# A change to a kernel

A Trainium2 kernel in raw Bass. Each change is traced through the code before it is run; then its result is given, and at the end why.

## The inputs

The reference program's inputs, by name, type and shape:

~~~text
x: float32 [6250, 64]
src: int32 [206250]
dst: int32 [206250]
edge_attr_16: float32 [206250, 16]
edge_attr_32: float32 [206250, 32]
L0_gnn_W1: float32 [80, 64]
L0_gnn_b1: float32 [64]
L0_gnn_Wres: float32 [64, 64]
L0_gnn_bres: float32 [64]
L1_gnn_Wq0: float32 [64, 64]
L1_gnn_bq0: float32 [64]
L1_gnn_Wk0: float32 [64, 64]
L1_gnn_bk0: float32 [64]
L1_gnn_Wv0: float32 [64, 64]
L1_gnn_bv0: float32 [64]
L1_gnn_We0: float32 [32, 64]
L1_gnn_Ws0: float32 [64, 64]
L1_gnn_bs0: float32 [64]
L1_gnn_Wq1: float32 [64, 64]
L1_gnn_bq1: float32 [64]
L1_gnn_Wk1: float32 [64, 64]
L1_gnn_bk1: float32 [64]
L1_gnn_Wv1: float32 [64, 64]
L1_gnn_bv1: float32 [64]
L1_gnn_We1: float32 [32, 64]
L1_gnn_Ws1: float32 [64, 64]
L1_gnn_bs1: float32 [64]
L1_gnn_Wq2: float32 [64, 64]
L1_gnn_bq2: float32 [64]
L1_gnn_Wk2: float32 [64, 64]
L1_gnn_bk2: float32 [64]
L1_gnn_Wv2: float32 [64, 64]
L1_gnn_bv2: float32 [64]
L1_gnn_We2: float32 [32, 64]
L1_gnn_Ws2: float32 [64, 64]
L1_gnn_bs2: float32 [64]
L1_gnn_prelu_a: float32 []
~~~

## The kernel

This version passes the check below. Parts that the changes do not touch are left out, as marked.

~~~python
import numpy as np
from contextlib import ExitStack
import concourse.bass as bass
# ... lines 4 to 9 stand in the diff
BIG = 1.0e30
EPS = 1e-5
T = 8
BE = 128 * T
W = 64
class Sizes:
    def __init__(self, n, e):
        self.n = n
        self.e = e
        self.blocks = -(-e // BE)
        self.blocks += self.blocks % 2
        self.tiles = -(-(n + 1 + W) // 128)
        self.nc = self.tiles * 128
        self.idle = n + 1
        self.smax = W + self.blocks + -(-(n + 1) // W) + 3
        assert self.idle + W <= self.nc and self.smax <= 512
class At:
    def __init__(self, i, c):
        self.i, self.c = i, c
    def __add__(self, d):
        return At(self.i, self.c + d)
    def __sub__(self, d):
        return At(self.i, self.c - d)
    @property
    def slot(self):
        return self.c % 3
    def times(self, k, add):
        return self.i * k + (self.c // 3 * k + add)
    def value(self):
        return self.i * 3 + self.c
def gnn_program(nc, z, a):
    ctx = ExitStack()
    with ctx:
        build(nc, z, a, ctx)
def build(nc, z, a, ctx):
    B, NCOL, NT, SM = z.blocks, z.nc, z.tiles, z.smax
    N = z.n
    def sb(name, shape, dt=F32):
        return ctx.enter_context(nc.sbuf_tensor(name, shape, dt))
    def pb(name, shape, dt=F32):
        return ctx.enter_context(nc.psum_tensor(name, shape, dt))
    def sem(name):
        return ctx.enter_context(nc.semaphore(name))
# ... lines 53 to 59 stand in the diff
    bd16 = sb("bd16", [128, T * 64])
    wkvq = sb("wkvq", [65, 3, 192])
    bd32 = sb("bd32", [128, 3, 256])
    wskip = sb("wskip", [65, 3, 64])
# ... lines 64 to 69 stand in the diff
    bf = sb("bf", [128, SM])
    tbl = sb("tbl", [128, 2, SM], I32)
    ntr = sb("ntr", [128, 1], I32)
    fl = sb("fl", [1, 2, B], I32)
    flf = sb("flf", [1, 2, B])
    wi = sb("wi", [1, 2, B], I32)
    pe_ = sb("pe_", [1, 4, B + 1])
    pcol = sb("pcol", [128, 2, 2])
    cmp_ = sb("cmp_", [128, 2, SM])
    dlh = sb("dlh", [128, 2, 128])
    ones = sb("ones", [128, 128])
# ... lines 81 to 125 stand in the diff
    def op(k, f, *waits):
        count[k] += 1
        def run(e):
            for s, v in waits:
                e.wait_ge(s, v)
            f(e).then_inc(done[k], 1)
        queue[k].append(run)
        return done[k], count[k]
    def dma(k, s, n, f, *waits):
        def run(e):
            for q, v in waits:
                e.wait_ge(q, v)
            f(e).then_inc(s, 16)
        queue[k].append(run)
        return s, n
    def last(k):
        return done[k], count[k]
    s_w = sem("s_w")
    nw = [0]
    def load(out, src, k="S"):
        nw[0] += 16
        dma(k, s_w, nw[0], lambda e, out=out, src=src: e.dma_start(out, src))
# ... lines 148 to 151 left out
    x_t = dma("S", s_x, 16, lambda e: e.dma_start(XR[:, :, :], a["x"].rearrange("(t p) c -> p t c", p=128)))
    dma("A", s_fl, 16, lambda e: e.dma_start(fl[:, 0, :], a["dst_first"]))
    fl_t = dma("A", s_fl, 32, lambda e: e.dma_start(fl[:, 1, :], a["dst_last"]))
    zb = op("V", lambda e: e.memset(bd16[:, :], 0.0))
    zb2 = op("V", lambda e: e.memset(bd32[:, :, :], 0.0))
    queue["S"].append(lambda e: e.wait_ge(*zb2))
    load(w1[0:64, :], a["W1"][0:64, :])
    load(w1[64:65, :], row(a["b1"], 1))
# ... lines 160 to 163 left out
    for l in range(3):
        for m, c in enumerate("kvq"):
            load(wkvq[0:64, l, 64 * m:64 * m + 64], a[f"W{c}{l}"])
            load(wkvq[64:65, l, 64 * m:64 * m + 64], row(a[f"b{c}{l}"], 1))
# ... lines 168 to 170 left out
        load(wskip[64:65, l, :], row(a[f"bs{l}"], 1))
    load(pra[:, :], a["prelu"].rearrange("(a m) -> a m", a=1).to_broadcast([64, 1]))
    w_t = (s_w, nw[0])
    op("G", lambda e: e.memset(ident[:, :], 0.0))
    op("G", lambda e: e.memset(cmat[:, :], 0.0))
    op("G", lambda e: e.memset(e0[:, :], 0.0))
    g0 = op("G", lambda e: e.memset(ones[:, :], 1.0))
    op("G", lambda e: e.affine_select(out=ident[:, :], in_=ident[:, :], compare_op=ALU.not_equal, fill=1.0,
                                      base=0, pattern=[[-1, 128]], channel_multiplier=1), g0)
    op("G", lambda e: e.affine_select(out=cmat[:, :], in_=cmat[:, :], compare_op=ALU.not_equal, fill=1.0,
                                      base=-127, pattern=[[128, W]], channel_multiplier=1))
# ... lines 182 to 188 stand in the diff
    v = op("V", lambda e: e.tensor_scalar(wi[:, 1, :], wi[:, 0, :], 6, None, ALU.arith_shift_right), v)
    v = op("V", lambda e: e.memset(pe_[:, :, :], 0.0), v)
    v = op("V", lambda e: e.memset(pe_[:, 3, :], 1.0), v)
    v = op("V", lambda e: e.tensor_copy(pe_[:, 0, 0:B], wi[:, 1, :]), v)
    v = op("V", lambda e: e.tensor_scalar(pe_[:, 0, 0:B], pe_[:, 0, 0:B], 1.0, None, ALU.add), v)
    v = op("V", lambda e: e.tensor_tensor_scan(pe_[:, 1, 1:B + 1], pe_[:, 3, 0:B], pe_[:, 0, 0:B], 0.0,
                                               ALU.mult, ALU.add), v)
    v = op("V", lambda e: e.scalar_tensor_tensor(pe_[:, 2, 0:B], pe_[:, 1, 0:B], -float(W), flf[:, 0, :],
                                                 ALU.mult, ALU.add), v)
    v = op("V", lambda e: e.tensor_tensor(pe_[:, 0, 0:B - 1], pe_[:, 2, 1:B], pe_[:, 2, 0:B - 1], ALU.subtract), v)
    v = op("V", lambda e: e.memset(pe_[:, 0, B - 1:B], 0.0), v)
    HB = B // 2
    for k in range(2):
        op("P", lambda e, k=k: e.matmul(pQ[0:HB, k:k + 1], pe_[:, 1, 1 + k:B + 1:2], ones[0:1, 0:1],
                                        start=True, stop=True), v, g_t)
        op("P", lambda e, k=k: e.matmul(pQ[0:HB, 2 + k:3 + k], pe_[:, 0, k:B:2], ones[0:1, 0:1],
                                        start=True, stop=True))
    p = op("P", lambda e: e.matmul(pQ[:, 4:5], ones[0:1, :], flf[:, 0, 0:1], start=True, stop=True))
    v = op("V", lambda e: e.tensor_copy(pcol[0:HB, :, :], pQ[0:HB, 0:4].rearrange("p (a b) -> p a b", a=2)), p)
    f0 = sb("f0", [128, 1])
    op("V", lambda e: e.tensor_copy(f0[:, :], pQ[:, 4:5]))
    for k in range(2):
        op("V", lambda e, k=k: e.tensor_scalar(cmp_[0:HB, k, :], iof[0:HB, :], pcol[0:HB, 0, k:k + 1], None,
                                               ALU.is_ge), v)
        v2 = op("V", lambda e, k=k: e.tensor_scalar(dlh[0:HB, k, :], ones[0:HB, :], pcol[0:HB, 1, k:k + 1], None,
                                                    ALU.mult))
    for k in range(2):
        op("P", lambda e, k=k: e.matmul(pS[:, 0:SM], ones[0:HB, :], cmp_[0:HB, k, :],
                                        start=k == 0, stop=k == 1), v2)
    for k in range(2):
        p = op("P", lambda e, k=k: e.matmul(pG[:, 0:SM], dlh[0:HB, k, :], cmp_[0:HB, k, :],
                                            start=k == 0, stop=k == 1))
    idle = float(z.idle)
    v = op("V", lambda e: e.scalar_tensor_tensor(bf[:, :], iof[:, :], float(W), pG[:, 0:SM], ALU.mult, ALU.add), p)
    v = op("V", lambda e: e.tensor_scalar(bf[:, :], bf[:, :], f0[:, 0:1], idle, ALU.add, ALU.min), v)
    v3 = op("V", lambda e: e.tensor_scalar(cmp_[:, 0, :], pS[:, 0:SM], float(B), idle, ALU.is_ge, ALU.mult), v)
# ... lines 225 to 247 stand in the diff
        s = op("A", lambda e: e.activation(st[:, 2, :], st[:, 1, :], ACT.Sqrt), v)
# ... lines 249 to 255 stand in the diff
            for j in range(m):
                w = [v, g_t] if c < 2 else [evs[c - 2]]
                pt = op("P", lambda e, c=c, j=j: e.transpose(bank[c % 2][0:64, 128 * j:128 * j + 128],
                                                             WK[:, 4 * c + j, :], ident[:, :]), *w)
            evs.append(op("A", lambda e, c=c, m=m: e.activation(
                hT[0:64, 512 * c:512 * c + 128 * m], bank[c % 2][0:64, 0:128 * m], ACT.Relu), pt))
# ... lines 262 to 270 stand in the diff
            for j in range(m):
                w = [evs[c // 2]] + ([free[c - 2]] if c >= 2 else [w_t])
                pt = op("P", lambda e, c=c, j=j: e.matmul(
# ... lines 274 to 293 stand in the diff
            n = min(512, NCOL - 512 * c)
            sl = slice(512 * c, 512 * c + n)
            wc = slice(0, n)
            buf = fbuf[:, 0, 0:n]
            buf2 = fbuf[:, 1, 0:n]
# ... lines 299 to 309 stand in the diff
            if kind == "mean":
                v = op("V", lambda e, buf=buf, sl=sl: e.tensor_scalar(hT[0:64, sl], buf, 0.0, None, ALU.max), v)
            elif kind == "mid":
                v = op("V", lambda e, buf=buf, buf2=buf2: e.tensor_scalar(buf2, buf, 0.0, pra[:, 0:1], ALU.min,
                                                                         ALU.mult), v)
                v = op("V", lambda e, buf=buf, buf2=buf2, sl=sl: e.scalar_tensor_tensor(
                    hT[0:64, sl], buf, 0.0, buf2, ALU.max, ALU.add), v)
            else:
                v = op("V", lambda e, buf=buf, sl=sl: e.tensor_copy(hT[0:64, sl], buf), v)
            op("V", lambda e, sl=sl: e.memset(acc[:, sl], 0.0))
            evs.append(v)
        return evs
    def add_rows(evs):
        bank = [pE[0], pE[1]]
        out = []
        for c in range(-(-NT // 8)):
            m = min(8, NT - 8 * c)
            for j in range(m):
                t = 8 * c + j
                w = [evs[t // 4]] + ([out[c - 2]] if c >= 2 else [])
                pt = op("P", lambda e, c=c, j=j, t=t: e.transpose(bank[c % 2][:, 64 * j:64 * j + 64],
                                                                  hT[0:64, 128 * t:128 * t + 128],
                                                                  ident[0:64, 0:64]), *w)
            out.append(op("V", lambda e, c=c, m=m: e.tensor_tensor(
                XR[:, 8 * c:8 * c + m, :], XR[:, 8 * c:8 * c + m, :],
                bank[c % 2][:, 0:64 * m].rearrange("p (t c) -> p t c", t=m), ALU.add), pt))
        return out
    spare = sem("spare")
    def edge_pass(name, kind, l, heads, start, qtab, kvtab, eat, ready):
# ... lines 339 to 360 stand in the diff
        s_g = [sem(f"{name}_g{u}") for u in range(3)]
        stage = {k: {o[2:]: o[0] for o in order[k]} for k in order}
        pos = {k: {o[2:]: n for n, o in enumerate(order[k])} for k in order}
# ... lines 364 to 371 stand in the diff
            e.sem_inc(spare, 1)
        def ge16(e, sems, per, s):
            e.wait_ge(sems[s.slot], s.times(16 * per, 16 * per))
        def v_O(e, s):
            u = s.slot
            ge16(e, s_i, 1, s)
            after(e, "P", "agg7", s - 3)
            return e.scalar_tensor_tensor(
                O[u][:, :, :], sdn[u][:, T:2 * T].unsqueeze(2).to_broadcast([128, T, W]),
                bf[:, bass.ds(s.value(), 1)],
                iof[:, 0:W].unsqueeze(1).to_broadcast([128, T, W]), ALU.subtract, ALU.is_equal)
# ... lines 383 to 389 stand in the diff
            if isinstance(s.i, int) and s.i == 0 and s.c == 0:
                return e.memset(cont[u][:, :], 0.0)
            return e.tensor_scalar(cont[u][:, :], sdn[before][:, 2 * T - 1:2 * T],
                                   bf[:, bass.ds(s.value(), 1)], None, ALU.is_equal)
        def v_kj(e, s):
            u = s.slot
            ge16(e, s_g, T, s)
            after(e, "P", "e1", s)
            after(e, "V", "alpha", s - 1)
            return e.tensor_tensor(kj[:, :, :], G[u][:, :, 0:64],
                                   pE[u][:, :].rearrange("p (j c) -> p j c", c=64), ALU.add)
        def v_vj(e, s):
            u = s.slot
            return e.tensor_tensor(vj[u][:, :, :], G[u][:, :, 64:128],
# ... lines 404 to 410 stand in the diff
            after(e, "V", "prod", s)
            return e.tensor_reduce(al[u][:, 0:H * T].rearrange("p (h j) -> p j h", h=H),
                                   kj[:, :, :].rearrange("p j (h c) -> p j h c", h=H), AX.X, ALU.add)
# ... lines 414 to 469 stand in the diff
            else:
# ... lines 471 to 478 stand in the diff
            if att:
                after(e, "V", "vj", s - 3)
                return e.matmul(pE[u][:, 0:256], ea[u][:, 0:128], bd32[:, l, :], start=True, stop=True)
            after(e, "A", "relu", s - 3)
            return e.matmul(pE[u][:, :], ea[u][:, 0:128], bd16[:, :], start=True, stop=False)
        def p_e1(e, s):
            u = s.slot
            return e.matmul(pE[u][:, 256:512], ea[u][:, 128:256], bd32[:, l, :], start=True, stop=True)
# ... lines 487 to 505 stand in the diff
            hold(e)
            return e.transpose(pAT[0:H * T, :], al[u][:, 0:H * T], ident[:, :])
        def p_Fb(e, s):
            after(e, "V", "scan", s)
            hold(e)
            return e.transpose(pFb[:, 0:H * T], Fs[0:H * T, :], ident[0:H * T, 0:H * T])
        def p_Mn(e, s, j):
# ... lines 513 to 526 stand in the diff
            if j == 0:
                if att:
                    after(e, "V", "vals", s)
                else:
# ... lines 531 to 581 stand in the diff
                    table[k][part](e, s, int(o[2 + len(part):])).then_inc(prog[k], 1)
# ... lines 583 to 589 stand in the diff
                    e.wait_ge(*w)
# ... lines 591 to 612 stand in the diff
                after(e, "A", "tb", s - 3)
                for h in range(2):
                    e.dma_start(dr[u][T * h:T * h + T, :],
                                a["dr"][bass.ds(b, 1)].rearrange("a p c -> (a p) c")).then_inc(s_l[u], 16)
        def sync(e):
            for w in ready:
# ... lines 619 to 626 stand in the diff
            ge16(e, s_i, 1, s)
            hold(e)
            after(e, "V", "vj", s - 3)
            hold(e)
            for j in range(T):
                e.indirect_dma_start(G[u][:, j, :], None, kvtab,
                                     bass.IndirectOffsetOnAxis(ap=sdn[u][:, j:j + 1], axis=0)).then_inc(s_g[u], 16)
        def pool(e):
            for w in ready:
# ... lines 636 to 643 stand in the diff
        queue["S"].append(sync)
# ... lines 645 to 662 stand in the diff
    o1 = dma("S", s_o, 16, lambda e: e.dma_start(
        a["out"][0:128 * full, :].rearrange("(t p) c -> p t c", p=128), XR[:, 0:full, :]), out[-1])
    if N % 128:
        o1 = dma("S", s_o, 32, lambda e: e.dma_start(a["out"][128 * full:N, :], XR[0:N % 128, full, :]))
    queue["S"].append(lambda e: e.wait_ge(*o1))
    block = ctx.enter_context(nc.Block())
    @block.sync
    def _(e):
        for f in queue["S"]:
            f(e)
    @block.gpsimd
    def _(e):
        for f in queue["G"]:
            f(e)
    @block.scalar
    def _(e):
        for f in queue["A"]:
# ... lines 680 to 685 left out
    def _(e):
        for f in queue["P"]:
            f(e)
def layout(x, src, dst, edge_attr_16, edge_attr_32, z):
# ... lines 690 to 695 left out
    s[:z.e] = src
# ... lines 697 to 702 left out
    out["sdn"] = np.ascontiguousarray(np.concatenate([s3, d3, nx], axis=1).transpose(0, 2, 1))
# ... lines 704 to 716 left out
def arrays_of(inputs, z):
    out = layout(*(np.asarray(inputs[k]) for k in ("x", "src", "dst", "edge_attr_16", "edge_attr_32")), z)
# ... lines 719 to 725 left out
def kernel(**inputs):
    import concourse.bacc as bacc
    from concourse.bass_utils import run_bass_kernel_spmd
    z = Sizes(inputs["x"].shape[0], inputs["src"].shape[0])
    arrays = arrays_of(inputs, z)
    nc = bacc.Bacc("TRN2", target_bir_lowering=False, num_devices=1)
    a = {k: nc.dram_tensor(f"in_{k}", v.shape, mybir.dt.from_np(v.dtype), kind="ExternalInput").ap()
         for k, v in arrays.items()}
    a["out"] = nc.dram_tensor("out_0", (z.n, 64), F32, kind="ExternalOutput").ap()
# ... lines 735 to 737 left out
~~~

## The check

Each version is built for the chip and then run in the instruction-level simulator with its race detector on. The run must end, and the outputs must be finite and agree with the reference within bounds. A version can fail by a data race, a semaphore race, a deadlock, NaN or inf, wrong values, a read of memory that it has not written, or a refusal by the build. The simulator fills memory that was never written with NaN and refuses most reads of bytes that still belong to an earlier tile.

## Change 1, to the kernel above

~~~diff
--- before.py
+++ after.py
@@ -4,6 +4,7 @@
 from concourse import mybir
 F32 = mybir.dt.float32
 I32 = mybir.dt.int32
+BF16 = mybir.dt.bfloat16
 ALU = mybir.AluOpType
 ACT = mybir.ActivationFunctionType
 AX = mybir.AxisListType
@@ -53,7 +54,8 @@
     XR = sb("XR", [128, NT, 64])
     WK = sb("WK", [128, NT, 64])
     hT = sb("hT", [65, NCOL])
-    acc = sb("acc", [128, NCOL])
+    acc = sb("acc", [66, NCOL])
+    SQ = sb("SQ", [128, NT, 64])
     st = sb("st", [128, 4, NT])
     w1 = sb("w1", [65, 64])
     wr = sb("wr", [65, 64])
@@ -64,6 +66,9 @@
     pra = sb("pra", [64, 1])
     ident = sb("ident", [128, 128])
     cmat = sb("cmat", [128, W])
+    cmb = sb("cmb", [128, W], BF16)
+    idb = sb("idb", [128, 128], BF16)
+    sel = sb("sel", [66, 2, 64])
     e0 = sb("e0", [64, 1])
     ioi = sb("ioi", [128, SM], I32)
     iof = sb("iof", [128, SM])
@@ -81,45 +86,52 @@
     n3 = sb("n3", [1, 2, SM])
     fbuf = sb("fbuf", [64, 2, 512])
     stg = sb("stg", [128, 2, 4, 192])
+    stq = sb("stq", [128, 2, 4, 192], BF16)
+    rq = sb("rq", [128, 4, 64])
     G = [sb(f"G{u}", [128, T, 128]) for u in range(3)]
     sdn = [sb(f"sdn{u}", [128, 3 * T], I32) for u in range(3)]
     ea = [sb(f"ea{u}", [128, 256]) for u in range(3)]
     dr = [sb(f"dr{u}", [16, 128], I32) for u in range(3)]
-    qw = [sb(f"qw{u}", [W, 64]) for u in range(3)]
+    qw = [sb(f"qw{u}", [W, 192], BF16) for u in range(3)]
     O = [sb(f"O{u}", [128, T, W]) for u in range(3)]
-    OTs = [sb(f"OTs{u}", [W, T, 128]) for u in range(3)]
+    Ob = [sb(f"Ob{u}", [128, T, W], BF16) for u in range(3)]
+    OTs = [sb(f"OTs{u}", [W, T, 128], BF16) for u in range(3)]
     kj = sb("kj", [128, T, 64])
     vj = [sb(f"vj{u}", [128, T, 64]) for u in range(3)]
-    vals = [sb(f"vals{u}", [128, T, 128]) for u in range(3)]
+    vals = [sb(f"vals{u}", [128, T, 66]) for u in range(3)]
     al = [sb(f"al{u}", [128, 2 * T]) for u in range(3)]
     tb = [sb(f"tb{u}", [16, 128]) for u in range(3)]
-    flg = sb("flg", [16, 128])
+    flg = [sb(f"flg{u}", [16, 128]) for u in range(3)]
     Fs = sb("Fs", [16, 128])
-    fw = [sb(f"fw{u}", [128, T, 4]) for u in range(3)]
+    fw = [sb(f"fw{u}", [128, T, 8], BF16) for u in range(3)]
     cont = [sb(f"cont{u}", [128, 1]) for u in range(3)]
-    cr = sb("cr", [128, 4])
+    cr = sb("cr", [128, 8], BF16)
+    fm = sb("fm", [128, T, 2])
     pbm = sb("pbm", [W, T + 1])
     X = sb("X", [W, 2, T + 1])
-    Mm = sb("Mm", [W, 4])
+    Mm = sb("Mm", [W, 2])
+    Mb = sb("Mb", [W, 8], BF16)
+    X1 = sb("X1", [W, 2, T + 1])
+    d1 = sb("d1", [128, T, 2])
     df = sb("df", [W, 2])
-    fb = sb("fb", [W, 128])
+    fb = sb("fb", [W, 66])
     dd = sb("dd", [128, T, 2])
     pE = [pb(f"pE{u}", [128, T * 64]) for u in range(3)]
-    pOT = pb("pOT", [W, T * 128])
+    pOT = pb("pOT", [W, T * 128], BF16)
+    pY = pb("pY", [128, 512])
     pQ = pb("pQ", [128, 512])
-    pY = pOT[:, 0:512]
     pS = pb("pS", [128, 512])
     pG = pb("pG", [128, 512])
     pAT = pS[0:16, 0:128]
     pFb = pS[:, 128:144]
-    pMn = pS[0:W, 160:160 + 4 * (T + 1)]
-    pMe = pS[:, 200:200 + 4 * T]
-    pFac = pG[:, 64:65]
-    def dram(name, shape):
-        return nc.dram_tensor(name, shape, F32, kind="Internal").ap()
-    PT = dram("PT", [NCOL, 64])
+    pMn = pS[0:W, 160:160 + 5 * (T + 1)]
+    pMe = pS[:, 256:256 + 5 * T]
+    pFac = pG[0:66, 64:65]
+    def dram(name, shape, dt=F32):
+        return nc.dram_tensor(name, shape, dt, kind="Internal").ap()
+    PT = dram("PT", [NCOL, 192], BF16)
     KV = [dram(f"KV{l}", [NCOL, 128]) for l in range(3)]
-    QT = [dram(f"QT{l}", [NCOL, 64]) for l in range(3)]
+    QT = [dram(f"QT{l}", [NCOL, 192], BF16) for l in range(3)]
     queue = {k: [] for k in "VAPGS"}
     done = {k: sem(f"done_{k}") for k in "VAPG"}
     count = dict.fromkeys("VAPG", 0)
@@ -182,7 +194,17 @@
     op("G", lambda e: e.affine_select(out=e0[:, :], in_=e0[:, :], compare_op=ALU.not_equal, fill=1.0,
                                       base=0, pattern=[[1, 1]], channel_multiplier=1))
     op("G", lambda e: e.iota(ioi[:, :], pattern=[[1, SM]], base=0, channel_multiplier=0))
+    op("G", lambda e: e.memset(sel[:, :, :], 1.0))
+    gs = last("G")
+    op("G", lambda e: e.affine_select(out=sel[:, 0, :], in_=sel[:, 0, :], compare_op=ALU.is_equal, fill=0.0,
+                                      base=-64, pattern=[[0, 64]], channel_multiplier=1), gs)
+    op("G", lambda e: e.affine_select(out=sel[:, 1, :].rearrange("p (a b) -> p a b", a=2),
+                                      in_=sel[:, 1, :].rearrange("p (a b) -> p a b", a=2),
+                                      compare_op=ALU.is_equal, fill=0.0,
+                                      base=-64, pattern=[[-1, 2], [0, 32]], channel_multiplier=1), gs)
     g_t = last("G")
+    op("V", lambda e: e.tensor_copy(cmb[:, :], cmat[:, :]), g_t)
+    op("V", lambda e: e.tensor_copy(idb[:, :], ident[:, :]), g_t)
     io_t = op("V", lambda e: e.tensor_copy(iof[:, :], ioi[:, :]), g_t)
     op("V", lambda e: e.tensor_copy(flf[:, :, :], fl[:, :, :]), fl_t)
     v = op("V", lambda e: e.tensor_tensor(wi[:, 0, :], fl[:, 1, :], fl[:, 0, :], ALU.subtract))
@@ -225,23 +247,23 @@
     v = op("V", lambda e: e.tensor_tensor(bf[:, :], bf[:, :], cmp_[:, 0, :], ALU.max), v3)
     op("V", lambda e: e.tensor_copy(tbl[:, 1, :], bf[:, :]), v)
     op("V", lambda e: e.tensor_scalar(tbl[:, 0, :], pS[:, 0:SM], float(B - 1), None, ALU.min))
-    v = op("V", lambda e: e.tensor_scalar(n3[:, 0, :], iof[0:1, :], 3.0, 2.0, ALU.mult, ALU.add))
+    v = op("V", lambda e: e.tensor_scalar(n3[:, 0, :], iof[0:1, :], 3.0, 3.0, ALU.mult, ALU.add))
     v = op("V", lambda e: e.tensor_scalar(n3[:, 0, :], n3[:, 0, :], pe_[:, 1, B:B + 1], None, ALU.is_le), v)
     v = op("V", lambda e: e.tensor_reduce(n3[:, 1, 0:1], n3[:, 0, :], AX.X, ALU.add), v)
     t_t = op("V", lambda e: e.tensor_copy(ntr[0:1, :], n3[:, 1, 0:1]), v)
     op("V", lambda e: e.memset(hT[64:65, :], 1.0))
     op("V", lambda e: e.memset(pMe, 0.0))
-    op("V", lambda e: e.memset(flg[:, :], 0.0))
     op("V", lambda e: e.memset(acc[:, :], 0.0))
     for u in range(3):
-        op("V", lambda e, u=u: e.memset(vals[u][:, :, 64:128], 1.0))
+        op("V", lambda e, u=u: e.memset(flg[u][:, :], 0.0))
+        op("V", lambda e, u=u: e.memset(vals[u][:, :, 64:66], 1.0))
     def norm_rows(xt):
         bank = [pQ, pY]
         v = op("V", lambda e: e.tensor_reduce(st[:, 0, :], XR[:, :, :], AX.X, ALU.add), xt)
         v = op("V", lambda e: e.tensor_scalar(st[:, 0, :], st[:, 0, :], 1.0 / 64, None, ALU.mult), v)
         v = op("V", lambda e: e.tensor_tensor(WK[:, :, :], XR[:, :, :], st[:, 0, :].unsqueeze(2).to_broadcast(
             [128, NT, 64]), ALU.subtract), v)
-        sq = acc[:, 0:NT * 64].rearrange("p (t c) -> p t c", c=64)
+        sq = SQ[:, :, :]
         v = op("V", lambda e: e.tensor_tensor(sq, WK[:, :, :], WK[:, :, :], ALU.mult), v)
         v = op("V", lambda e: e.tensor_reduce(st[:, 1, :], sq, AX.X, ALU.add), v)
         v = op("V", lambda e: e.tensor_scalar(st[:, 1, :], st[:, 1, :], 1.0 / 64, EPS, ALU.mult, ALU.add), v)
@@ -249,7 +271,6 @@
         v = op("V", lambda e: e.reciprocal(st[:, 3, :], st[:, 2, :]), s)
         v = op("V", lambda e: e.tensor_tensor(WK[:, :, :], WK[:, :, :], st[:, 3, :].unsqueeze(2).to_broadcast(
             [128, NT, 64]), ALU.mult), v)
-        op("V", lambda e: e.memset(acc[:, 0:NT * 64], 0.0))
         evs = []
         for c in range(-(-NT // 4)):
             m = min(4, NT - 4 * c)
@@ -262,9 +283,10 @@
         return evs
     s_t = [sem(f"s_t{l}") for l in range(2)]
     nt = [0, 0]
-    def tables(evs, lhs_n, weights, outs):
+    def tables(evs, lhs_n, weights, kv, qt):
         bank = [pE[0], pE[1]]
-        free = []
+        free, qs = [], []
+        nt0 = nt[0]
         for c in range(-(-NT // 2)):
             m = min(2, NT - 2 * c)
             g = (c // 2) % 2
@@ -274,20 +296,36 @@
                     bank[c % 2][:, lhs_n * j:lhs_n * j + lhs_n], hT[:, 256 * c + 128 * j:256 * c + 128 * j + 128],
                     weights, start=True, stop=True), *w)
             w = [pt] + ([(s_t[g], nt[g])] if c % 2 == 0 and nt[g] else [])
+            if c % 2 == 0 and len(qs) > 1:
+                w.append(qs[-2])
             ev = op("A", lambda e, c=c, m=m, g=g: e.activation(
                 stg[:, g, 2 * (c % 2):2 * (c % 2) + m, 0:lhs_n],
                 bank[c % 2][:, 0:lhs_n * m].rearrange("p (t c) -> p t c", t=m), ACT.Copy), *w)
             free.append(ev)
             if c % 2 == 1 or 2 * c + m >= NT:
                 t0, tn = 4 * (c // 2), min(4, NT - 4 * (c // 2))
-                for tab, c0, cn in outs:
+                if kv is not None:
                     nt[g] += 16
-                    dma("S", s_t[g], nt[g], lambda e, tab=tab, t0=t0, tn=tn, g=g, c0=c0, cn=cn: e.dma_start(
-                        tab[128 * t0:128 * (t0 + tn), :].rearrange("(t p) c -> p t c", p=128),
-                        stg[:, g, 0:tn, c0:c0 + cn]), ev)
+                    dma("S", s_t[g], nt[g], lambda e, t0=t0, tn=tn, g=g: e.dma_start(
+                        kv[128 * t0:128 * (t0 + tn), :].rearrange("(t p) c -> p t c", p=128),
+                        stg[:, g, 0:tn, 0:128]), ev)
+                src = stg[:, g, 0:tn, lhs_n - 64:lhs_n]
+                hi, mi, lo = (stq[:, g, 0:tn, 64 * k:64 * k + 64] for k in range(3))
+                rr = rq[:, 0:tn, :]
+                w = [ev] + ([(s_t[g], nt[g] - 16 * (kv is not None))] if c > 3 or nt0 else [])
+                v = op("V", lambda e, a=hi, b=src: e.tensor_copy(a, b), *w)
+                v = op("V", lambda e, a=rr, b=src, c_=hi: e.tensor_tensor(a, b, c_, ALU.subtract), v)
+                v = op("V", lambda e, a=mi, b=rr: e.tensor_copy(a, b), v)
+                v = op("V", lambda e, a=lo, b=rr, c_=mi: e.tensor_tensor(a, b, c_, ALU.subtract), v)
+                qs.append(v)
+                nt[g] += 16
+                dma("S", s_t[g], nt[g], lambda e, t0=t0, tn=tn, g=g: e.dma_start(
+                    qt[128 * t0:128 * (t0 + tn), :].rearrange("(t p) c -> p t c", p=128),
+                    stq[:, g, 0:tn, :]), v)
         return [(s_t[0], nt[0]), (s_t[1], nt[1])]
-    def fold(kind, l, vt):
+    def fold(kind, l, vt, rows=66):
         bank = [pQ, pY]
+        bank2 = [pE[1], pE[2]]
         evs = []
         lhs = wr[:, :] if kind == "mean" else wskip[:, l, :]
         for c in range(-(-NCOL // 512)):
@@ -299,11 +337,15 @@
             w = [w_t, vt] if c < 2 else [evs[c - 2]]
             pt = op("P", lambda e, c=c, sl=sl, n=n: e.matmul(bank[c % 2][0:64, 0:n], lhs, hT[:, sl],
                                                              start=True, stop=True), *w)
+            pd = op("P", lambda e, c=c, sl=sl, n=n: e.matmul(bank2[c % 2][0:64, 0:n], sel[0:rows, rows - 65, :],
+                                                             acc[0:rows, sl], start=True, stop=True))
             v = last("V")
             if kind == "mean":
-                v = op("V", lambda e, sl=sl, buf=buf: e.tensor_scalar(buf, acc[64:128, sl], 1.0, None, ALU.max), vt, v)
+                v = op("V", lambda e, c=c, n=n, buf=buf: e.tensor_scalar(buf, bank2[c % 2][0:64, 0:n], 1.0, None,
+                                                                         ALU.max), vt, v, pd)
             else:
-                v = op("V", lambda e, sl=sl, buf=buf: e.tensor_scalar(buf, acc[64:128, sl], 1e-16, None, ALU.add), vt, v)
+                v = op("V", lambda e, c=c, n=n, buf=buf: e.tensor_scalar(buf, bank2[c % 2][0:64, 0:n], 1e-16, None,
+                                                                         ALU.add), vt, v, pd)
             v = op("V", lambda e, buf=buf: e.reciprocal(buf, buf), v)
             v = op("V", lambda e, buf=buf, sl=sl: e.tensor_tensor(buf, acc[0:64, sl], buf, ALU.mult), v)
             v = op("V", lambda e, buf=buf, c=c, n=n: e.tensor_tensor(buf, buf, bank[c % 2][0:64, 0:n], ALU.add), v, pt)
@@ -339,22 +381,25 @@
         H, C = heads, 64 // heads
         scale = 1.0 / float(np.sqrt(np.float32(C)))
         att = kind == "att"
+        AR = 64 + H
         if att:
             order = {
-                "V": ["B flag", "B scan", "A O", "A last", "A cont", "B fw", "B cr", "A kj", "B pbm", "B X",
-                      "B Mm", "B df", "A vj", "A prod", "B d", "A alpha", "B vals", "B facc", "B acc"],
-                "P": ["B aT", "A e0", "A e1", "B Fb"] + [f"A OT{m}" for m in range(T)]
-                     + [f"B Mn{j}" for j in range(T + 1)] + [f"A q{j}" for j in range(T)]
-                     + [f"B Me{j}" for j in range(T)] + ["B fac"] + [f"B agg{j}" for j in range(T)],
-                "A": ["A tb", "A OTs", "B fb", "B w"],
+                "V": ["B scan", "A O", "C facc", "C acc", "B fm", "B fhi", "B flo", "B cr", "A kj", "B pbm",
+                      "B X1", "B X", "B Mm", "B Mhi", "B Mlo", "B df", "A vj", "B d1", "B d", "A prod",
+                      "A alpha", "B vals", "A last", "A cont", "A flag"],
+                "P": ["B Fb", "A e0", "A e1"] + [f"A OT{m}" for m in range(T)]
+                     + [f"B Mn{j}" for j in range(T + 1)] + [f"A q{j}" for j in range(3 * T)]
+                     + [f"B Me{j}" for j in range(T)] + ["A aT", "B fac"] + [f"B agg{j}" for j in range(T)],
+                "A": ["A tb", "A Ob", "A OTs", "B fb", "B fbw", "B w"],
             }
         else:
             order = {
-                "V": ["A O", "B acc"],
+                "V": ["A O", "C acc"],
                 "P": [f"A OT{m}" for m in range(T)] + [f"B agg{j}" for j in range(T)]
-                     + ["A e0"] + [f"A q{j}" for j in range(T)],
-                "A": ["A OTs", "A relu"],
+                     + ["A e0"] + [f"A q{j}" for j in range(3 * T)],
+                "A": ["A Ob", "A OTs", "A relu"],
             }
+        lead = {"A": 1, "B": 0, "C": -1}
         prog = {k: sem(f"{name}_{k}") for k in "VPA"}
         s_i = [sem(f"{name}_i{u}") for u in range(3)]
         s_l = [sem(f"{name}_l{u}") for u in range(3)]
@@ -364,8 +409,8 @@
         K = {k: len(order[k]) for k in order}
         NL = 4 if att else 2
         def val(k, o, s):
-            t1 = s + 1 if stage[k][o] == "B" else s
-            return (t1 + 3).times(3 * K[k], 0) + (t1.c % 3) * K[k] + pos[k][o] + 1
+            t4 = s + (4 - lead[stage[k][o]])
+            return t4.times(3 * K[k], 0) + (t4.c % 3) * K[k] + pos[k][o] + 1
         def after(e, k, o, s):
             e.wait_ge(prog[k], val(k, o, s))
         def hold(e):
@@ -383,7 +428,7 @@
         def v_last(e, s):
             u = s.slot
             after(e, "P", f"Mn{T}", s - 3)
-            return e.tensor_tensor(fw[u][:, :, H:H + 1], sdn[u][:, T:2 * T].unsqueeze(2),
+            return e.tensor_tensor(fw[u][:, :, 2 * H:2 * H + 1], sdn[u][:, T:2 * T].unsqueeze(2),
                                    sdn[u][:, 2 * T:3 * T].unsqueeze(2), ALU.not_equal)
         def v_cont(e, s):
             u, before = s.slot, (s - 1).slot
@@ -404,7 +449,7 @@
                                    pE[u][:, :].rearrange("p (j c) -> p j c", c=64), ALU.add)
         def v_prod(e, s):
             after(e, "V", "kj", s)
-            after(e, "P", "q7", s)
+            after(e, "P", "q23", s)
             return e.tensor_tensor(kj[:, :, :], kj[:, :, :], pQ[:, :].rearrange("p (j c) -> p j c", c=64), ALU.mult)
         def v_alpha(e, s):
             u = s.slot
@@ -414,56 +459,79 @@
         def v_flag(e, s):
             u = s.slot
             after(e, "A", "tb", s)
-            after(e, "V", "scan", s - 1)
-            return e.tensor_tensor(flg[0:H * T, 1:128], tb[u][0:H * T, 0:127], tb[u][0:H * T, 1:128], ALU.subtract)
+            return e.tensor_tensor(flg[u][0:H * T, 1:128], tb[u][0:H * T, 0:127], tb[u][0:H * T, 1:128],
+                                   ALU.subtract)
         def v_scan(e, s):
+            u = s.slot
             after(e, "V", "flag", s)
             after(e, "P", "aT", s)
-            return e.tensor_tensor_scan(Fs[0:H * T, :], flg[0:H * T, :], pAT[0:H * T, :], -BIG, ALU.add, ALU.max)
-        def v_fw(e, s):
+            return e.tensor_tensor_scan(Fs[0:H * T, :], flg[u][0:H * T, :], pAT[0:H * T, :], -BIG, ALU.add, ALU.max)
+        def v_fm(e, s):
             u = s.slot
             after(e, "P", "Fb", s)
             after(e, "V", "last", s)
-            return e.tensor_tensor(fw[u][:, :, 0:H], pFb[:, 0:H * T].rearrange("p (h j) -> p j h", h=H),
-                                   fw[u][:, :, H:H + 1].to_broadcast([128, T, H]), ALU.mult)
+            return e.tensor_tensor(fm[:, :, 0:H], pFb[:, 0:H * T].rearrange("p (h j) -> p j h", h=H),
+                                   fw[u][:, :, 2 * H:2 * H + 1].to_broadcast([128, T, H]), ALU.mult)
+        def v_fhi(e, s):
+            after(e, "V", "fm", s)
+            return e.tensor_copy(fw[s.slot][:, :, 0:H], fm[:, :, 0:H])
+        def v_flo(e, s):
+            u = s.slot
+            after(e, "V", "fhi", s)
+            return e.tensor_tensor(fw[u][:, :, H:2 * H], fm[:, :, 0:H], fw[u][:, :, 0:H], ALU.subtract)
+        NM = 2 * H + 1
+        pmn = pMn[:, 0:(T + 1) * NM].rearrange("p (j h) -> p j h", h=NM)
+        pme = pMe[:, 0:T * NM].rearrange("p (j h) -> p j h", h=NM)
         def v_cr(e, s):
             u = s.slot
             after(e, "V", "cont", s)
-            return e.tensor_scalar(cr[:, 0:H + 1], pMe[:, (T - 1) * (H + 1):T * (H + 1)], cont[u][:, 0:1], None,
-                                   ALU.mult)
-        pmn = pMn[:, 0:(T + 1) * (H + 1)].rearrange("p (j h) -> p j h", h=H + 1)
-        pme = pMe[:, 0:T * (H + 1)].rearrange("p (j h) -> p j h", h=H + 1)
+            return e.tensor_scalar(cr[:, 0:NM], pme[:, T - 1, :], cont[u][:, 0:1], None, ALU.mult)
         def v_pbm(e, s):
             after(e, "P", f"Mn{T}", s)
-            after(e, "V", "X", s - 1)
-            return e.tensor_scalar(pbm[:, :], pmn[:, :, H], -1.0, BIG, ALU.add, ALU.mult)
+            return e.tensor_scalar(pbm[:, :], pmn[:, :, 2 * H], -1.0, BIG, ALU.add, ALU.mult)
+        def v_X1(e, s):
+            after(e, "V", "pbm", s)
+            return e.tensor_tensor(X1[:, 0:H, :], pmn[:, :, 0:H].rearrange("p j h -> p h j"),
+                                   pbm[:, :].unsqueeze(1).to_broadcast([W, H, T + 1]), ALU.add)
         def v_X(e, s):
-            after(e, "V", "pbm", s)
-            return e.tensor_tensor(X[:, 0:H, :], pmn[:, :, 0:H].rearrange("p j h -> p h j"),
-                                   pbm[:, :].unsqueeze(1).to_broadcast([W, H, T + 1]), ALU.add)
+            after(e, "V", "X1", s)
+            return e.tensor_tensor(X[:, 0:H, :], pmn[:, :, H:2 * H].rearrange("p j h -> p h j"),
+                                   X1[:, 0:H, :], ALU.add)
         def v_Mm(e, s):
             after(e, "V", "X", s)
             return e.tensor_reduce(Mm[:, 0:H], X[:, 0:H, :], AX.X, ALU.max)
+        def v_Mhi(e, s):
+            after(e, "V", "Mm", s)
+            return e.tensor_copy(Mb[:, 0:H], Mm[:, 0:H])
+        def v_Mlo(e, s):
+            after(e, "V", "Mhi", s)
+            return e.tensor_tensor(Mb[:, H:2 * H], Mm[:, 0:H], Mb[:, 0:H], ALU.subtract)
         def v_df(e, s):
-            after(e, "V", "Mm", s)
+            after(e, "A", "fbw", s - 1)
             return e.tensor_tensor(df[:, 0:H], X[:, 0:H, T], Mm[:, 0:H], ALU.subtract)
+        def v_d1(e, s):
+            u = s.slot
+            after(e, "P", f"Me{T - 1}", s)
+            return e.tensor_tensor(d1[:, :, 0:H], al[u][:, 0:H * T].rearrange("p (h j) -> p j h", h=H),
+                                   pme[:, :, 0:H], ALU.subtract)
         def v_d(e, s):
-            u = s.slot
-            after(e, "P", "Me7", s)
-            return e.tensor_tensor(dd[:, :, 0:H], al[u][:, 0:H * T].rearrange("p (h j) -> p j h", h=H),
-                                   pme[:, :, 0:H], ALU.subtract)
+            after(e, "V", "d1", s)
+            return e.tensor_tensor(dd[:, :, 0:H], d1[:, :, 0:H], pme[:, :, H:2 * H], ALU.subtract)
         def v_vals(e, s):
             u = s.slot
             after(e, "A", "w", s)
             after(e, "V", "vj", s)
-            return e.tensor_tensor(vals[u][:, :, 0:64], vj[u][:, :, :], vals[u][:, :, 64:128], ALU.mult)
+            return e.tensor_tensor(
+                vals[u][:, :, 0:64].rearrange("p j (h c) -> p j h c", h=H),
+                vj[u][:, :, :].rearrange("p j (h c) -> p j h c", h=H),
+                vals[u][:, :, 64:64 + H].unsqueeze(3).to_broadcast([128, T, H, C]), ALU.mult)
         base_of = {}
         def v_facc(e, s):
             base_of[s.c] = e.value_load(tbl[0:1, 1, bass.ds(s.value(), 1)], min_val=0, max_val=z.idle)
             after(e, "P", "agg7", s)
             after(e, "V", "acc", s - 1)
-            c = acc[:, bass.ds(base_of[s.c], 1)]
-            return e.tensor_scalar(c, c, pFac, None, ALU.mult)
+            c = acc[0:AR, bass.ds(base_of[s.c], 1)]
+            return e.tensor_scalar(c, c, pFac[0:AR, :], None, ALU.mult)
         def v_acc(e, s):
             if att:
                 after(e, "V", "facc", s)
@@ -471,8 +539,8 @@
                 base_of[s.c] = e.value_load(tbl[0:1, 1, bass.ds(s.value(), 1)], min_val=0, max_val=z.idle)
                 after(e, "V", "acc", s - 1)
             after(e, "P", "agg7", s)
-            c = acc[:, bass.ds(base_of[s.c], W)]
-            return e.tensor_tensor(c, c, pG[:, 0:64], ALU.add)
+            c = acc[0:AR, bass.ds(base_of[s.c], W)]
+            return e.tensor_tensor(c, c, pG[0:AR, 0:64], ALU.add)
         def p_e0(e, s):
             u = s.slot
             ge16(e, s_l, NL, s)
@@ -487,19 +555,18 @@
         def p_OT(e, s, m):
             u = s.slot
             if m == 0:
-                after(e, "V", "O", s)
-                after(e, "A", "OTs", s - 1)
+                after(e, "A", "Ob", s)
                 hold(e)
-            return e.transpose(pOT[:, 128 * m:128 * m + 128], O[u][:, m, :], ident[:, :])
-        def p_q(e, s, j):
-            u = s.slot
-            if j == 0:
+            return e.transpose(pOT[:, 128 * m:128 * m + 128], Ob[u][:, m, :], idb[:, :])
+        def p_q(e, s, n):
+            u = s.slot
+            j, k = n // 3, n % 3
+            if n == 0:
                 after(e, "A", "OTs", s)
-                if att:
-                    after(e, "V", "prod", s - 1)
+                hold(e)
             out = pQ if att else pE[u]
-            return e.matmul(out[:, 64 * j:64 * j + 64], OTs[u][:, j, :], qw[u][:, :],
-                            start=att, stop=att or j == T - 1)
+            return e.matmul(out[:, 64 * j:64 * j + 64], OTs[u][:, j, :], qw[u][:, 64 * k:64 * k + 64],
+                            start=att and k == 0, stop=k == 2 if att else n == 3 * T - 1)
         def p_aT(e, s):
             u = s.slot
             after(e, "V", "alpha", s)
@@ -513,14 +580,16 @@
             u = s.slot
             if j == 0:
                 after(e, "V", "cr", s)
-            lhs = cmat[:, :] if j == T else O[u][:, j, :]
-            rhs = cr[:, 0:H + 1] if j == T else fw[u][:, j, 0:H + 1]
+                hold(e)
+            lhs = cmb[:, :] if j == T else Ob[u][:, j, :]
+            rhs = cr[:, 0:NM] if j == T else fw[u][:, j, 0:NM]
             return e.matmul(pmn[:, j, :], lhs, rhs, start=True, stop=True)
         def p_Me(e, s, j):
             u = s.slot
             if j == 0:
-                after(e, "V", "Mm", s)
-            return e.matmul(pme[:, j, :], OTs[u][:, j, :], Mm[:, 0:H + 1],
+                after(e, "V", "Mlo", s)
+                hold(e)
+            return e.matmul(pme[:, j, :], OTs[u][:, j, :], Mb[:, 0:NM],
                             start=True, stop=True)
         def p_agg(e, s, j):
             u = s.slot
@@ -531,51 +600,57 @@
                     after(e, "A", "relu", s)
                 if not att:
                     after(e, "V", "acc", s - 1)
-            return e.matmul(pG[:, 0:64], vals[u][:, j, :], O[u][:, j, :], start=j == 0, stop=j == T - 1)
+            return e.matmul(pG[0:AR, 0:64], vals[u][:, j, 0:AR], O[u][:, j, :], start=j == 0, stop=j == T - 1)
         def p_fac(e, s):
-            after(e, "A", "fb", s)
+            after(e, "A", "fbw", s)
             after(e, "V", "acc", s - 1)
-            return e.matmul(pFac, fb[:, :], e0[:, :], start=True, stop=True)
+            return e.matmul(pFac[0:AR, :], fb[:, 0:AR], e0[:, :], start=True, stop=True)
         def a_tb(e, s):
             u = s.slot
             ge16(e, s_l, NL, s)
             after(e, "V", "flag", s - 3)
             return e.activation(tb[u][0:H * T, :], dr[u][0:H * T, :], ACT.Identity, scale=BIG)
+        def a_Ob(e, s):
+            u = s.slot
+            after(e, "V", "O", s)
+            after(e, "P", f"Mn{T}" if att else "OT7", s - 3)
+            return e.activation(Ob[u][:, :, :], O[u][:, :, :], ACT.Copy)
         def a_OTs(e, s):
             u = s.slot
             after(e, "P", "OT7", s)
-            after(e, "P", "Me7" if att else "q7", s - 3)
+            after(e, "P", "Me7" if att else "q23", s - 3)
             return e.activation(OTs[u][:, :, :], pOT[:, :].rearrange("p (a b) -> p a b", a=T), ACT.Copy)
         def a_fb(e, s):
             after(e, "V", "df", s)
             after(e, "P", "fac", s - 1)
             return e.activation(
-                fb[:, :].rearrange("p (a h c) -> p a h c", a=2, h=H),
-                df[:, 0:H].unsqueeze(1).unsqueeze(3).to_broadcast([64, 2, H, C]), ACT.Exp, scale=scale)
+                fb[:, 0:64].rearrange("p (h c) -> p h c", h=H),
+                df[:, 0:H].unsqueeze(2).to_broadcast([W, H, C]), ACT.Exp, scale=scale)
+        def a_fbw(e, s):
+            return e.activation(fb[:, 64:64 + H], df[:, 0:H], ACT.Exp, scale=scale)
         def a_w(e, s):
             u = s.slot
             after(e, "V", "d", s)
             after(e, "P", "agg7", s - 3)
-            return e.activation(vals[u][:, :, 64:128].rearrange("p j (h c) -> p j h c", h=H),
-                                dd[:, :, 0:H].unsqueeze(3).to_broadcast([128, T, H, C]), ACT.Exp, scale=scale)
+            return e.activation(vals[u][:, :, 64:64 + H], dd[:, :, 0:H], ACT.Exp, scale=scale)
         def a_relu(e, s):
             u = s.slot
-            after(e, "P", "q7", s)
+            after(e, "P", "q23", s)
             after(e, "P", "agg7", s - 3)
             return e.activation(vals[u][:, :, 0:64], pE[u][:, :].rearrange("p (j c) -> p j c", c=64), ACT.Relu)
-        table = {"V": dict(O=v_O, last=v_last, cont=v_cont, kj=v_kj, vj=v_vj, prod=v_prod, alpha=v_alpha,
-                           flag=v_flag, scan=v_scan, fw=v_fw, cr=v_cr, pbm=v_pbm, X=v_X, Mm=v_Mm, df=v_df,
+        table = {"V": dict(fm=v_fm, fhi=v_fhi, flo=v_flo, X1=v_X1, Mhi=v_Mhi, Mlo=v_Mlo, d1=v_d1, O=v_O, last=v_last, cont=v_cont, kj=v_kj, vj=v_vj, prod=v_prod, alpha=v_alpha,
+                           flag=v_flag, scan=v_scan, cr=v_cr, pbm=v_pbm, X=v_X, Mm=v_Mm, df=v_df,
                            d=v_d, vals=v_vals, facc=v_facc, acc=v_acc),
                  "P": dict(e0=p_e0, e1=p_e1, OT=p_OT, q=p_q, aT=p_aT, Fb=p_Fb, Mn=p_Mn, Me=p_Me, agg=p_agg,
                            fac=p_fac),
-                 "A": dict(tb=a_tb, OTs=a_OTs, fb=a_fb, w=a_w, relu=a_relu)}
+                 "A": dict(tb=a_tb, OTs=a_OTs, Ob=a_Ob, fb=a_fb, fbw=a_fbw, w=a_w, relu=a_relu)}
         def emit(e, k, t, stages):
             for n, o in enumerate(order[k]):
                 if o[0] not in stages:
                     e.wait_ge(prog[k], (t + 4).times(3 * K[k], 0) + (t + 4).c % 3 * K[k] + n)
                     e.sem_inc(prog[k], 1)
                     continue
-                s = t if o[0] == "B" else t + 1
+                s = t + lead[o[0]]
                 f = table[k].get(o[2:])
                 if f is None:
                     part = o[2:].rstrip("0123456789")
@@ -583,7 +658,7 @@
                 else:
                     f(e, s).then_inc(prog[k], 1)
         def count_of(e):
-            return e.value_load(ntr[0:1, 0:1], min_val=1, max_val=(SM - 1) // 3)
+            return e.value_load(ntr[0:1, 0:1], min_val=1, max_val=(SM - 2) // 3)
         def engine(k):
             def run(e):
                 for w in start[k]:
@@ -591,22 +666,24 @@
                 e.sem_inc(prog[k], 3 * K[k])
                 n = count_of(e)
                 emit(e, k, At(0, -1), "A")
+                emit(e, k, At(0, 0), "AB")
                 with e.Fori(0, n) as i:
-                    for c in range(3):
-                        emit(e, k, At(i, c), "AB")
-                emit(e, k, At(n, 0), "B")
+                    for c in (1, 2, 3):
+                        emit(e, k, At(i, c), "ABC")
+                emit(e, k, At(n, 1), "BC")
+                emit(e, k, At(n, 2), "C")
                 e.wait_ge(prog[k], val_end(k, n))
                 hold(e)
             return run
         def val_end(k, n):
-            return n * (3 * K[k]) + 5 * K[k]
+            return n * (3 * K[k]) + 7 * K[k]
         def loads(e, s):
             u = s.slot
             b = e.value_load(tbl[0:1, 0, bass.ds(s.value(), 1)], min_val=0, max_val=B - 1)
             base = e.value_load(tbl[0:1, 1, bass.ds(s.value(), 1)], min_val=0, max_val=z.idle)
             after(e, "V", "cont" if att else "O", s - 2 if att else s - 3)
             e.dma_start(sdn[u][:, :], a["sdn"][bass.ds(b, 1)].rearrange("a p c -> (a p) c")).then_inc(s_i[u], 16)
-            after(e, "P", "q7", s - 3)
+            after(e, "P", "q23", s - 3)
             e.dma_start(ea[u][:, 0:eat.shape[2]], eat[bass.ds(b, 1)].rearrange("a p c -> (a p) c")).then_inc(s_l[u], 16)
             e.dma_start(qw[u][:, :], qtab[bass.ds(base, W), :]).then_inc(s_l[u], 16)
             if att:
@@ -619,8 +696,9 @@
                 e.wait_ge(*w)
             n = count_of(e)
             loads(e, At(0, 0))
+            loads(e, At(0, 1))
             with e.Fori(0, n) as i:
-                for c in (1, 2, 3):
+                for c in (2, 3, 4):
                     loads(e, At(i, c))
         def gathers(e, s):
             u = s.slot
@@ -636,8 +714,9 @@
                 e.wait_ge(*w)
             n = count_of(e)
             gathers(e, At(0, 0))
+            gathers(e, At(0, 1))
             with e.Fori(0, n) as i:
-                for c in (1, 2, 3):
+                for c in (2, 3, 4):
                     gathers(e, At(i, c))
         for k in "VPA":
             queue[k].append(engine(k))
@@ -645,18 +724,18 @@
         if att:
             queue["G"].append(pool)
     evs = norm_rows(x_t)
-    ready = tables(evs, 64, w1[:, :], [(PT, 0, 64)])
+    ready = tables(evs, 64, w1[:, :], None, PT)
     vt = last("V")
     edge_pass("m", "mean", 0, 1, {"V": [t_t], "P": [w_t, vt], "A": [t_t]}, PT, None, a["ea16"], ready + [t_t])
-    evs = fold("mean", 0, last("V"))
+    evs = fold("mean", 0, last("V"), 65)
     out = add_rows(evs)
     evs = norm_rows(out[-1])
     for l in range(3):
-        ready = tables(evs, 192, wkvq[:, l, :], [(KV[l], 0, 128), (QT[l], 128, 64)])
-        vt = op("V", lambda e: e.memset(Mm[:, :], 1.0))
+        ready = tables(evs, 192, wkvq[:, l, :], KV[l], QT[l])
+        vt = op("V", lambda e: e.memset(Mb[:, :], 1.0))
         edge_pass(f"a{l}", "att", l, 2 if l < 2 else 1, {"V": [], "P": [vt], "A": [vt]},
                   QT[l], KV[l], a["ea32"], ready + [t_t])
-        evs = fold("mid" if l < 2 else "last", l, last("V"))
+        evs = fold("mid" if l < 2 else "last", l, last("V"), 66 if l < 2 else 65)
     out = add_rows(evs)
     s_o = sem("s_o")
     full = N // 128
~~~

### Trace

1. The diff, in order.
- Header: BF16 alias.
- Buffers: `acc` shrinks to 66 partitions; `SQ`, `cmb`, `idb`, `sel`, `stq`, `rq`, `Ob`, `fm`, `Mb`, `X1`, `d1` are new; `qw`, `OTs`, `fw`, `cr` become bf16; `vals` is 66 wide; `flg` is tripled.
- PSUM: `pOT` is bf16, `pY` gets a bank of its own, `pMn`/`pMe`/`pFac` move. PT and QT become 192 wide in bf16.
- Setup: `sel` is built on G, `cmb`/`idb` on V; the `n3` threshold goes from 2.0 to 3.0.
- `norm_rows`: squares go to `SQ`, and the `acc` memset is removed.
- `tables`: a three-part bf16 split through `stq`/`rq`, with `s_t`.
- `fold`: a second matmul `pd` from `acc` into `bank2 = [pE[1], pE[2]]`.
- `edge_pass`: stage C, new orders, `lead`, `val`, hi/lo pairs, 24 `q` matmuls, `Ob`, `fbw`, two blocks loaded ahead.
- Tail: calls of `tables` and `fold`, and the `Mb` memset.

2. PSUM space. pE is 3 × 512 × 4 B, three banks. `pOT` is 1024 × 2 B = 2048 B, one bank. `pY`, `pQ`, `pS` and `pG` take one each. The sum is 8, which fits. In `pS`, `pMn` covers columns 160 to 204 for H=2 and `pMe` 256 to 295, disjoint from `pFb` at 128 to 143. The transposes have bf16 in and bf16 out, the combination the Trainium skill gives for PSUM (transposes write the input dtype), and runs of 128 are even.

3. Trip count. `n3` counts i with 3i+3 <= total, so n = floor(total/3). Blocks run A at 0, then A 1 / B 0, then the loop t=1..3n, then B 3n+1 and C 3n, then C 3n+1: blocks 0 to 3n+1, at least total. `loads` gives 0, 1, then 2..3n+1, the same set.

4. Semaphore values. For a stage, `val` is (s+4-lead)K+pos+1, and emission at t = s-lead starts from (t+4)K. At t=-1 that is 3K, which the initial `e.sem_inc(prog[k], 3 * K[k])` supplies. The last t is 3n+2, ending at (3n+7)K, equal to `val_end`. The counts agree.

5. Does the new order deadlock? At trip t, V `scan`(t) needs `aT`(t), which P issued at t-1 after `alpha`(t). `Ob`(t+1) needs `O`(t+1), next on V. P then does OT, A does OTs, `cr` frees Mn, `Mlo` frees Me, `alpha`(t+1) frees aT, and `fbw`(t) frees fac. `facc`(t-1) needs `agg7`(t-1), already issued at t-1. No cycle appears.

6. Dropped waits in the pass. OT no longer waits for OTs(s-1), but `after(e, "A", "Ob", s)` counts past OTs(s-1) on A, so `pOT` is free. `q` no longer waits for prod(s-1); Mn(t) waited for `cr`(t), later on V than prod(t), so `pQ` is free. `df` lost its wait for Mm, but `Mhi` earlier on V waited for it. The bf16 matmul groups carry `hold(e)` after their waits.

7. New names. `Mb` is set to 1.0 before each att pass, so column 2H is 1. `sel` row 64 (variant 0) and rows 64 and 65 (variant 1) follow from `base=-64`; both selects wait on `gs`. `vals` columns 64:66 are set to 1.0, so AR=65 in the mean pass reads a count. `qw` is covered by e0's `s_l` wait, ahead of q on P.

8. `fold`, reads of `acc`. `pd` is a P instruction reading `acc[0:rows, sl]`. Its only waits are those of `pt`: `[w_t, vt]` for c<2, `evs[c - 2]` after. Is `vt = last("V")` the end of the edge pass? `last` returns `done[k], count[k]`; the edge pass increments `prog`, not `done`, so `vt` is an operation before the pass. The engine's closing wait, `e.wait_ge(prog[k], val_end(k, n))`, is on its own k only. P's last wait on V accumulation is for acc(s-1) with s=3n+1, which is acc(3n). So V's acc(3n+1) is unordered with `pd` of chunks 0 and 1. Earlier `acc` was read in `fold` only by V, in its own order. The overlap exists where the last base falls below column 1024, certainly if NCOL <= 1024. For a larger graph the base can lie in a chunk ordered through `evs`, so the size decides.

9. `fold`, bank reuse afterwards. For layers 0 and 1 the returned `evs` go straight to the next layer's `tables(evs, 192, ...)`, whose banks are `[pE[0], pE[1]]`. Even chunks of `fold` put `pd` in pE[1], read by V in `tensor_scalar(buf, bank2[c % 2][0:64, 0:n], 1e-16, ...)`. With NCOL above 1024 there are m >= 3 chunks. P's strongest wait inside `fold` is evs[m-3], for the last chunk. The last even chunk is m-1 or m-2, later than that.
Next on P, `tables` c=0 writes pE[0]; c=1 waits `[evs[c // 2]]` = evs[0] plus `w_t`, with no `free` entry, and writes pE[1]. Example m=3: pt2 and pd2 wait evs[0]; pd2 writes pE[1]; V chunk 2 is to read it; P's c=1 matmul needs only evs[0] and overwrites pE[1]. Example m=8: P has waited evs[5], while V reads chunk 6 from pE[1] after evs[5]. Nothing makes P wait for that read.

10. Does anything else close it? The former banks of `fold`, pQ and pY, were not those of `tables`; the new `bank2` brings the overlap. No V to P wait stands between. The Trainium skill says semaphore guards belong per bank and quadrant, and a TensorE write against a VectorE read there is a collision with wrong data. `add_rows` after the mean fold has the same shape: c=1 writes pE[1] with evs[2] and evs[3], too early once there are five or more chunks.

11. The two cases cover every size: m <= 2 leaves step 8's race on `acc`, m >= 3 leaves step 9's on pE[1]. Step 8 may also appear first at larger sizes.

12. Remaining: `stq` reuse waits on `s_t` from the previous use, `rq` is V only, and `stg` reuse waits `qs[-2]`. No operand illegality is seen. Weighing: ordering is missing between P and V at the new `pd` matmul, whatever the graph size, and the values would be right on a lucky schedule. The forecast is that the race detector stops this version with a data race.

Verdict before the run: it fails with a data race (chance of passing: 5 in 100).

### Result

The version failed with a data race.

~~~text
PsumBankConflict: PSUM bank conflict (core 0): DVE READ(pE1) and the earlier PE WRITE(pE1) both use PSUM bank 1, partitions 0-31, and nothing orders them: the earlier instruction is PE instruction #8474 and engine DVE is only synchronized with PE instructions through #8458.
Prior Instruction I-8143 :  PE Matmult wait:S[done_V]>=124 out=[dt.float32@pE1_set+448:[[512, 128], [1, 64]]] in=[dt.float32@ident_set:[[128, 64], [1, 64]], dt.float32@hT_set+1920:[[6400, 64], [1, 128]]] start_tensor_calc=True stop_tensor_calc=True is_transpose=True tile_size=(64, 128) tile_position=(0, 0)  update:S[done_P]++1
Current Instruction I-3686 : DVE TensorScalarPtr wait:S[done_P]>=135 out=[dt.float32@fbuf_set:[[1024, 64], [1, 256]]] in=[dt.float32@pE1_set:[[512, 64], [1, 256]], 1] op0=AluOpType.max reverse0=False op1=AluOpType.bypass reverse1=False apply_transpose=False is_tensor_scalar_addr=False is_scalar_tensor_tensor=False is_tensor_tensor_scan=False negate_second_output=False  update:S[done_V]++1
~~~

## Trying a fix

Step 10 found this. PE's write is `add_rows` chunk 1, transpose t=15 (`hT` 1920, `pE1` 448); DVE's 256-column `max` is the mean `fold`'s thirteenth chunk, still reading `pE[1]`. DVE's PE bound 8458 precedes 8474. Step 8's missing order on `acc` is mended too.

~~~diff
--- before.py
+++ after.py
@@ -326,5 +326,5 @@
     def fold(kind, l, vt, rows=66):
         bank = [pQ, pY]
-        bank2 = [pE[1], pE[2]]
+        bank2 = [pG, pE[2]]
         evs = []
         lhs = wr[:, :] if kind == "mean" else wskip[:, l, :]
@@ -673,4 +673,7 @@
                 emit(e, k, At(n, 1), "BC")
                 emit(e, k, At(n, 2), "C")
+                if k == "P":
+                    e.wait_ge(prog["V"], val_end("V", n))
+                    hold(e)
                 e.wait_ge(prog[k], val_end(k, n))
                 hold(e)
~~~

`tables` and `add_rows` never write `pG` or `pE[2]`. The closing wait of P on V's final count puts the last `acc` update, and its read of `pG`, before `pd`. V needs nothing later from P, so no deadlock arises. The next pass writes either bank only after V work that follows `fold`. No PSUM is added. The attention layers may still hide a numeric or ordering fault, which keeps the chance below certainty. Chance of passing: 77 in 100.

The patched version passed the check.

The run confirms that with `bank2 = [pG, pE[2]]` and P's closing wait the check no longer stops; no attention fault showed. The version was not run on a chip, and neither hunk was tested alone. The patch cures the fault. Step 8's race is closed by order in the code. It gives up the overlap of `fold`'s first `pt` with V's last `acc`; only `pd` needed that wait.

## Why change 1 failed

The rule, from the Trainium skill's PSUM page, is that two engines need a semaphore order per bank and quadrant. Before the change V took the divisor from `acc[64:128, sl]`, and `fold` used no pE bank, so neither hazard existed.

A chip could be harmed: the j=0 to 3 transposes can overwrite columns 0 to 255 before the read, and a simultaneous access collides (not run).

The trace in hindsight. Steps 9 and 10 hold and decide the case; the pair reported is the one in `add_rows` that step 10 added. Step 1's "move" fits only `pMe` (column 200 to 256): `pMn` still starts at column 160 and only widens, and `pFac` keeps column 64 on fewer partitions; nothing rests on it.

Step 9's `tables` conflict in the layers is not shown by the message but has the same cause; the new `bank2` removes it. Step 8's race on `acc` is a second fault in the code, which no run reported. At 6400 columns it likely does not bite, since the last block's base probably lies beyond column 1024.

To carry over. When a scratch result moves into a PSUM bank, find the next writer of that bank in the following phase and check that its waits, or earlier waits on the same engine, reach the last chunk's read, not only an earlier chunk's.
